# A change to a kernel

A Trainium2 kernel in Tile for eight cores. Each change is traced through the code before it is run; then its result is given, and at the end why.

## The inputs

From the reference program:

~~~python
kernel_name = 'mk_decoder_postln_d1_seqx_r4_4fc5f6'
~~~

The reference program's inputs, by name, type and shape, before any split over the cores:

~~~text
x: bfloat16 [2, 512, 1024]
ctx_4096: bfloat16 [2, 1024, 1024]
L0_attn_wq: bfloat16 [4096, 1024]
L0_attn_wk: bfloat16 [1024, 1024]
L0_attn_wv: bfloat16 [1024, 1024]
L0_attn_wo: bfloat16 [1024, 4096]
L0_xattn_x1_scale: bfloat16 [1]
L0_xattn_x1_zp: bfloat16 [1]
L0_xattn_x2_scale: bfloat16 [1]
L0_xattn_x2_zp: bfloat16 [1]
L0_ffn_w_gate: bfloat16 [2752, 1024]
L0_ffn_w_up: bfloat16 [2752, 1024]
L0_ffn_w_down: bfloat16 [1024, 2752]
~~~

## The kernel

This version passes the check below.

~~~python
import concourse.bass as bass
from concourse import mybir
from concourse.masks import make_identity
BF = mybir.dt.bfloat16
F32 = mybir.dt.float32
I16 = mybir.dt.int16
U8 = mybir.dt.uint8
ALU = mybir.AluOpType
ACTF = mybir.ActivationFunctionType
AX = mybir.AxisListType
ENG = mybir.EngineType
G8 = [list(range(8))]
ORDER = """
warm kA0 vA0 kA0e:a vA0e:a kA1 q00 kA1e:a q01 q00e:a q03 q01e:a sc q02 q03e:a u0s q02e:a u1s u0m q11 u1m u0x
kB q11e:v u1x u0n u2s kBe:v u0t u2m u3s u0y:a q13 u3m u2x q10 u1n q13e:a u2n u1t q10e:a u0p u1y:v u3x u4s vA1
u0o:v u4m u2t vA1e:a vB u2y:a u3n u4x u2p fq0:v u3t u2o:v u1p vBe:a u5s u4n u1o:a q12 u3y:a fq2:v fq5:a fq2b
u5m u3p q12e:a u4t u3o:a u7s u4y:a w013 u7m u5x w012 w011 w013e:v u7x u5n u6s w003 w011e:v w012e:a u6m u5t
w003e:a u4p u5y:a w010 u7n u6x w001 w010e:v fq5b u7t rs001 u4o:a fq0b u7y:a w002 u6n w001e:a u5p fq3:v w002e:a
u6t u5o:a fq7:v w000 u6y:a fq7b u7p fq6:v w000e:a u6p u7o:a fq6b rs000 u6o:a fq3b fq1:a w103 fq4:v w100
w103e:a fq4b fq1b w112 w100e:a w102 m0a w112e:a w113 w102e:a m0b w113e:a w101 m0c rs011 w110 w101e:a m0d m0e
w111 w110e:a w111e:a m0f m0g:a rs010 m0h m0i m1a m0j m0k m1b m1c m0l m0m m1d m0n m0o m1e m0p:a ag0 m1f m1g:a
m1h m1i g02 m1j g02s p02 m1k m1l m1m m1n m1o p02t g00 m1p:a p02g ag1 p02c p00 g00s g01 p00t p00g p00c g11 g01s
p01 g11s p11 p01t p01g p01c g12 p11t p11g p11c d001 g12s p12 d001e:a d003 p12t d002 p12g d003e:v p12c d000
d002e:a g10 d000e:a rs100 p10 g10s d013 p10t d012 p10g d013e:v p10c d011 d012e:a d010 d011e:a d112 d010e:a
d111 rs101 d112e:a d110 d111e:a d113 d110e:a d102 d113e:a d101 d102e:a d100 d101e:a f0a d103 d100e:v f0b rs110
d103e:a rs111 f0c f0d f0e f0f f1a f0g f1b f2a f1c f2b o0 f1d f2c f1e f2d f1f f2e f1g f2f f2g o1 o2
""".split()
ALL = ("core_a", "core_b", "hbm")
def input_shard_spec():
    return {
        "ctx_4096": ("core_a", None, None),
        "L0_attn_wq": (ALL, None),
        "L0_attn_wk": (ALL, None),
        "L0_attn_wv": (ALL, None),
        "L0_attn_wo": (None, ALL),
        "L0_ffn_w_gate": (ALL, None),
        "L0_ffn_w_up": (ALL, None),
        "L0_ffn_w_down": (None, ALL),
    }
def kernel(tc, ins, outs):
    nc = tc.nc
    x, ctx, out = ins["x"], ins["ctx_4096"], outs[0]
    wq, wk, wv, wo = (ins["L0_attn_" + n] for n in ("wq", "wk", "wv", "wo"))
    wg, wu, wd = (ins["L0_ffn_w_" + n] for n in ("gate", "up", "down"))
    sb = tc.sbuf_pool(name="sb", bufs=1)
    wk2 = tc.sbuf_pool(name="wk2", bufs=2)
    psS = tc.psum_pool(name="psS", bufs=2)
    psM = tc.psum_pool(name="psM", bufs=3)
    psT = tc.psum_pool(name="psT", bufs=1)
    man = tc.manual_schedule(engines={ENG.PE, ENG.DVE, ENG.Activation, ENG.SP, ENG.Pool})
    with sb as sb, wk2 as wp, psS as psS, psM as psM, psT as psT, man:
        xT = [sb.tile([128, 8, 512], BF, name=f"xT{h}", tag=f"xT{h}") for h in range(2)]
        wqT = sb.tile([128, 8, 512], BF, name="wqT")
        wkT = sb.tile([128, 8, 128], BF, name="wkT")
        wvT = sb.tile([128, 8, 128], BF, name="wvT")
        woT = sb.tile([128, 4, 1024], BF, name="woT")
        wgT = sb.tile([128, 8, 384], BF, name="wgT")
        wuT = sb.tile([128, 8, 384], BF, name="wuT")
        wdT = sb.tile([128, 3, 1024], BF, name="wdT")
        KT = sb.tile([128, 2, 512], BF, name="KT")
        V = sb.tile([128, 2, 4, 128], BF, name="V")
        cr = sb.tile([128, 8, 1024], BF, name="cr", tag="big0")
        cq = sb.tile([128, 8, 1024], BF, name="cq", tag="big1")
        xo = [sb.tile([128, 512], BF, name=f"xo{h}") for h in range(2)]
        QT = [sb.tile([128, 4, 512], BF, name=f"QT{h}") for h in range(2)]
        OT = [sb.tile([128, 4, 512], BF, name=f"OT{h}") for h in range(2)]
        red = [[sb.tile([128, 512], BF, name=f"red{i}{h}") for h in range(2)] for i in range(2)]
        part = [sb.tile([128, 4, 1024], BF, name=f"part{h}") for h in range(2)]
        x2f = [sb.tile([128, 512], F32, name=f"x2f{h}") for h in range(2)]
        allx = [None, None]
        ident = sb.tile([128, 128], BF, name="ident")
        make_identity(nc, ident[:])
        mask = sb.tile([128, 256], F32, name="mask")
        nc.gpsimd.memset(mask[:], 0.0)
        nc.gpsimd.affine_select(out=mask[:], in_=mask[:], compare_op=ALU.is_ge, fill=1e30,
                                base=128, pattern=[[-1, 256]], channel_multiplier=1)
        nc.gpsimd.affine_select(out=mask[:], in_=mask[:], compare_op=ALU.is_ge, fill=1e30,
                                base=-1, pattern=[[1, 256]], channel_multiplier=-1)
        mhalf = sb.tile([128, 1], F32, name="mhalf")
        nc.gpsimd.memset(mhalf[:], -0.5)
        ones1 = sb.tile([1, 128], F32, name="ones1")
        nc.gpsimd.memset(ones1[:], 1.0)
        eps1 = sb.tile([1, 2], F32, name="eps1")
        nc.gpsimd.memset(eps1[:], 0.0)
        nc.gpsimd.memset(eps1[:, 1:2], 1e-5)
        fold = [sb.tile([128, 128], F32, name=f"fold{h}") for h in range(2)]
        for h in range(2):
            nc.gpsimd.memset(fold[h][:], 0.0)
        for base in (0, 64, -64):
            nc.gpsimd.affine_select(out=fold[0][:], in_=fold[0][:], compare_op=ALU.not_equal, fill=0.5,
                                    base=base, pattern=[[-1, 128]], channel_multiplier=1)
        for q in range(2):
            blk = fold[1][q * 64:(q + 1) * 64, q * 64:(q + 1) * 64]
            for base in (0, 32, -32):
                nc.gpsimd.affine_select(out=blk, in_=blk, compare_op=ALU.not_equal, fill=0.5,
                                        base=base, pattern=[[-1, 64]], channel_multiplier=1)
        perm = sb.tile([128, 2, 16, 2, 2], BF, name="perm")
        nc.gpsimd.memset(perm[:], 0.0)
        for c in range(2):
            nc.gpsimd.affine_select(out=perm[:, c], in_=perm[:, c], compare_op=ALU.not_equal, fill=1.0,
                                    base=-32 * c, pattern=[[-2, 16], [-64, 2], [-1, 2]], channel_multiplier=1)
        mvB = sb.tile([128, 2], F32, name="mvB")
        nc.gpsimd.memset(mvB[:], 0.0)
        def tx(dst, src, eng=None):
            (eng or nc.sync).dma_start_transpose(out=dst, in_=src)
        def tx_x(h, b, eng=None):
            tx(xT[h][:, :, b * 256:(b + 1) * 256], x[b, h * 256:(h + 1) * 256, :], eng)
        tx(wkT[:], wk[:, :])
        tx_x(0, 0)
        tx(wvT[:], wv[:, :])
        tx_x(0, 1)
        for g in range(4):
            tx(wqT[:, :, g * 128:(g + 1) * 128], wq[g * 128:(g + 1) * 128, :])
        tx_x(1, 0)
        tx_x(1, 1)
        tx(woT[:], wo[:, :])
        for d, s in ((wgT, wg), (wuT, wu)):
            tx(d[:, :, 0:256], s[0:256, :])
            tx(d[:, :, 256:384], s[216:344, :])
        tx(wdT[:, 0:2, :], wd[:, 0:256])
        tx(wdT[:, 2:3, :], wd[:, 216:344])
        scb = sb.tile([128, 4], BF, name="scb")
        sc = sb.tile([128, 8], F32, name="sc")
        for j, n in enumerate(("x1_scale", "x1_zp", "x2_scale", "x2_zp")):
            nc.gpsimd.dma_start(out=scb[:, j:j + 1], in_=ins["L0_xattn_" + n][:].partition_broadcast(128))
        for k in range(4):
            nc.sync.dma_start(out=cr[:, 2 * k:2 * k + 2, :], in_=ctx[0, k * 256:(k + 1) * 256, :].rearrange("(a p) d -> p a d", p=128))
        pid = nc.sync.partition_id()
        xrows = x.rearrange("b t d -> (b t) d")
        own = [xrows[bass.ds(pid * 64 + (pid // 4) * 256 + h * 256, 64), :] for h in range(2)]
        for c in range(2):
            nc.sync.dma_start(out=xo[0][c * 64:(c + 1) * 64, :], in_=own[0][:, c * 512:(c + 1) * 512])
        for q in range(2):
            for c in range(2):
                nc.sync.dma_start(out=xo[1][q * 64 + c * 32:q * 64 + c * 32 + 32, :],
                                  in_=own[1][:, c * 512:(c + 1) * 512].rearrange("(i s u) d -> s i u d", s=2, u=2)[q])
        nc.gpsimd.memset(wdT[0:40, 2, :], 0.0)
        def mm512():
            return psM.tile([128, 512], F32, name="mm")
        def ev(eng, dst, src, mul=None):
            if eng == "a":
                if mul is None:
                    nc.scalar.copy(out=dst, in_=src)
                else:
                    nc.scalar.mul(out=dst, in_=src, mul=mul)
            elif mul is None:
                nc.vector.tensor_copy(dst, src)
            else:
                nc.vector.tensor_scalar(out=dst, in0=src, scalar1=mul, scalar2=None, op0=ALU.mult)
        ops = {}
        def op(name, fn):
            ops[name] = fn
        R = {}
        def scalars():
            nc.vector.tensor_copy(sc[:, 0:4], scb[:])
            nc.vector.reciprocal(sc[:, 4:5], sc[:, 0:1])
            nc.vector.reciprocal(sc[:, 5:6], sc[:, 2:3])
            nc.vector.tensor_tensor(out=sc[:, 6:7], in0=sc[:, 0:1], in1=sc[:, 2:3], op=ALU.mult)
        op("sc", scalars)
        def fq_x(k, eng):
            v = wp.tile([128, 1024], I16 if eng == "a" else U8, name="fqv", bufs=3)
            R["fq", k] = v, eng
            if eng == "a":
                nc.scalar.activation(out=v[:], in_=cr[:, k, :], func=ACTF.Relu, scale=sc[:, 5:6], bias=sc[:, 3:4])
            else:
                nc.vector.tensor_scalar(out=v[:], in0=cr[:, k, :], scalar1=sc[:, 5:6], scalar2=sc[:, 3:4], op0=ALU.mult, op1=ALU.add)
        def fq_b(k):
            v, eng = R["fq", k]
            if eng == "a":
                nc.vector.tensor_scalar(out=cq[:, k, :], in0=v[:], scalar1=255.0, scalar2=sc[:, 3:4], op0=ALU.min, op1=ALU.subtract)
            else:
                nc.vector.tensor_scalar(out=cq[:, k, :], in0=v[:], scalar1=sc[:, 3:4], scalar2=None, op0=ALU.subtract)
        for k in range(8):
            op(f"fq{k}", lambda eng, k=k: fq_x(k, eng))
            op(f"fq{k}b", lambda k=k: fq_b(k))
        warm = sb.tile([128, 512], BF, name="warm")
        nc.vector.memset(warm[:], 0.0)
        def warmup():
            ps = mm512()
            for i in range(10):
                nc.tensor.matmul(ps[:], warm[:, 0:128], warm[:], start=True, stop=True)
        op("warm", warmup)
        def kproj(n, h, b0, nb):
            o, N = b0 * 256, nb * 256
            ps = R[n] = mm512()
            for k in range(8):
                nc.tensor.matmul(ps[:, 0:N], wkT[:, k, :], xT[h][:, k, o:o + N], start=k == 0, stop=k == 7)
        def kproj_e(n, h, b0, nb, eng):
            ev(eng, KT[:, b0:b0 + nb, h * 256:(h + 1) * 256], R[n][:, 0:nb * 256].rearrange("p (b t) -> p b t", t=256))
        def vproj(n, h, b0, nb):
            ps = R[n] = mm512()
            for j in range(2 * nb):
                o = (b0 * 2 + j) * 128
                for k in range(8):
                    nc.tensor.matmul(ps[:, j * 128:(j + 1) * 128], xT[h][:, k, o:o + 128],
                                     wvT[:, k, :], start=k == 0, stop=k == 7)
        def vproj_e(n, h, b0, nb, eng):
            ev(eng, V[:, b0:b0 + nb, 2 * h:2 * h + 2, :], R[n][:, 0:256 * nb].rearrange("p (b t n) -> p b t n", t=2, n=128))
        for s, h, b0, nb in (("A0", 0, 0, 1), ("A1", 0, 1, 1), ("B", 1, 0, 2)):
            op("k" + s, lambda a=("k" + s, h, b0, nb): kproj(*a))
            op("k" + s + "e", lambda eng, a=("k" + s, h, b0, nb): kproj_e(*a, eng))
            op("v" + s, lambda a=("v" + s, h, b0, nb): vproj(*a))
            op("v" + s + "e", lambda eng, a=("v" + s, h, b0, nb): vproj_e(*a, eng))
        def qproj(h, g):
            ps = R["q", h, g] = mm512()
            for k in range(8):
                nc.tensor.matmul(ps[:], wqT[:, k, g * 128:(g + 1) * 128], xT[h][:, k, :], start=k == 0, stop=k == 7)
        def qproj_e(h, g, eng):
            ev(eng, QT[h][:, g, :], R["q", h, g][:], -128.0 ** -0.5)
        for h in range(2):
            for g in range(4):
                op(f"q{h}{g}", lambda h=h, g=g: qproj(h, g))
                op(f"q{h}{g}e", lambda eng, h=h, g=g: qproj_e(h, g, eng))
        class Unit:
            def __init__(self, h, b, gp):
                self.h, self.b, self.gp = h, b, gp
                self.m0 = [128 if 2 * h + qh == 0 else 0 for qh in range(2)]
            def s1(self):
                h, b, gp = self.h, self.b, self.gp
                S = self.S = psS.tile([128, 4, 256], F32, name="S")
                for qh in range(2):
                    m0, qb = self.m0[qh], 2 * h + qh
                    for g in range(2):
                        nc.tensor.matmul(S[:, 2 * qh + g, m0:256], QT[h][:, 2 * gp + g, b * 256 + qh * 128:b * 256 + qh * 128 + 128],
                                         KT[:, b, qb * 128 - 128 + m0:qb * 128 + 128], start=True, stop=True, skip_group_check=True)
            def max(self):
                nm = self.nm = wp.tile([128, 4], F32, name="nm", bufs=6)
                for g in range(4):
                    v = self.S[:, g, self.m0[g // 2]:256]
                    nc.vector.tensor_tensor_reduce(out=v, in0=v, in1=mask[:, self.m0[g // 2]:256], scale=1.0, scalar=3e38,
                                                   op0=ALU.add, op1=ALU.min, accum_out=nm[:, g:g + 1])
            def exp(self):
                P = self.P = wp.tile([128, 4, 256], BF, name="P")
                sm = self.sm = wp.tile([128, 4], F32, name="sm", bufs=6)
                for g in range(4):
                    m = self.m0[g // 2]
                    nc.scalar.activation(out=P[:, g, m:256], in_=self.S[:, g, m:256], func=ACTF.Exp, bias=self.nm[:, g:g + 1],
                                         scale=-1.0, accum_out=sm[:, g:g + 1])
            def norm(self):
                P = self.P
                rs = wp.tile([128, 4], F32, name="rs", bufs=6)
                nc.vector.reciprocal(rs[:], self.sm[:])
                for g in range(4):
                    m = self.m0[g // 2]
                    nc.vector.tensor_scalar(out=P[:, g, m:256], in0=P[:, g, m:256], scalar1=rs[:, g:g + 1], scalar2=None, op0=ALU.mult)
            def tr(self):
                P, m0 = self.P, self.m0
                PTp = self.PTp = psT.tile([128, 2, 4, 128], BF, name="pt")
                for n in (1, 0):
                    for g in range(4):
                        if n * 128 >= m0[g // 2]:
                            nc.tensor.transpose(PTp[:, n, g, :], P[:, g, n * 128:(n + 1) * 128], ident[:])
            def tr_e(self, eng):
                PT, PTp = wp.tile([128, 2, 4, 128], BF, name="PTs"), self.PTp
                self.PT = PT
                if self.h == 0:
                    ev(eng, PT[:, 1], PTp[:, 1])
                    ev(eng, PT[:, 0, 2:4], PTp[:, 0, 2:4])
                else:
                    ev(eng, PT[:], PTp[:])
            def pv(self):
                h, b, gp = self.h, self.b, self.gp
                po = self.po = mm512()
                for qh in range(2):
                    qb = 2 * h + qh
                    ns = [n for n in range(2) if n * 128 >= self.m0[qh]]
                    for n in ns:
                        nc.tensor.matmul(po[:, qh * 256:(qh + 1) * 256], V[:, b, qb - 1 + n, :],
                                         self.PT[:, n, 2 * qh:2 * qh + 2, :].rearrange("p g q -> p (g q)"),
                                         start=n == ns[0], stop=n == 1)
            def pv_e(self, eng):
                h, b, gp = self.h, self.b, self.gp
                ev(eng, OT[h][:, 2 * gp:2 * gp + 2, b * 256:(b + 1) * 256].rearrange("p g (t q) -> p g t q", t=2),
                   self.po[:].rearrange("p (t g q) -> p g t q", t=2, g=2))
        for i, (h, gp, b) in enumerate((h, gp, b) for h in range(2) for gp in range(2) for b in range(2)):
            u = Unit(h, b, gp)
            for s, f in zip("smxntypo", (u.s1, u.max, u.exp, u.norm, u.tr, u.tr_e, u.pv, u.pv_e)):
                op(f"u{i}{s}", f)
        def tsel(ap, t):
            return ap.rearrange("p (j t) -> p j t", t=4)[:, :, t]
        turn = [0]
        def coll(**kw):
            turn[0] += 1
            return tc.collective(replica_groups=G8, sems=1, stream=f"s{turn[0] % 3}", **kw)
        def rs_piece(i, h, c):
            if h == 0:
                pieces = [(part[h][:, :, c * 512:(c + 1) * 512], red[i][h][c * 64:(c + 1) * 64, :])]
            else:
                pieces = [(part[h][:, 2 * c:2 * c + 2, d * 512:(d + 1) * 512], red[i][h][c * 64 + d * 32:c * 64 + d * 32 + 32, :])
                          for d in range(2)]
            srcs, dsts = [p[0] for p in pieces], [p[1] for p in pieces]
            with coll(shared_outs=dsts, shared_ins=srcs) as cc:
                (s,) = cc.sems
                inc = 0
                for src, dst in pieces:
                    inc += cc.remote_dma_broadcast_einops(dst, src, remote_sem=s, reduce="R (S i) t d -> S (i t) d", op=ALU.add, sizes={"S": 8})
                cc.wait_inc(s, inc, acquire=dsts, acquire_for_writing=srcs)
        def proj(n, h, lhs, rhsT, nk, c, t):
            ps = R[n] = mm512()
            for k in range(nk):
                nc.tensor.matmul(ps[:], tsel(lhs[:, k, :], t), rhsT[:, k, c * 512:(c + 1) * 512], start=k == 0, stop=k == nk - 1)
        def proj_e(n, h, c, t, eng, mul=None):
            ev(eng, part[h][:, t, c * 512:(c + 1) * 512], R[n][:], mul)
        for h in range(2):
            for c in range(2):
                for t in range(4):
                    n = f"w{h}{c}{t}"
                    op(n, lambda n=n, h=h, c=c, t=t: proj(n, h, OT[h], woT, 4, c, t))
                    op(n + "e", lambda eng, n=n, h=h, c=c, t=t: proj_e(n, h, c, t, eng))
                    n = f"d{h}{c}{t}"
                    op(n, lambda n=n, h=h, c=c, t=t: proj(n, h, inter[h], wdT, 3, c, t))
                    op(n + "e", lambda eng, n=n, h=h, c=c, t=t: proj_e(n, h, c, t, eng, 128.0))
                for i in range(2):
                    op(f"rs{i}{h}{c}", lambda i=i, h=h, c=c: rs_piece(i, h, c))
        class LN:
            def __init__(self, h, sub=None):
                self.h, self.sub = h, sub
                self.r = slice(0, 128) if sub is None else slice(sub * 64, sub * 64 + 64)
            def stats(self, y):
                self.y, r = y, self.r
                st = wp.tile([128, 6], F32, name="st", bufs=4)
                nc.vector.bn_stats(st[r], y)
                self.mv = wp.tile([128, 2], F32, name="mv", bufs=4) if self.sub is None else mvB
                nc.vector.bn_aggr(self.mv[r], st[r])
            def fold(self):
                fp, r = mm512(), self.r
                self.fp = fp[r, 0:2]
                kw = {} if self.sub is None else dict(tile_position=(0, self.sub * 64), skip_group_check=True)
                nc.tensor.matmul(self.fp, ones1[:, r], eps1[:], start=True, stop=False, **kw)
                nc.tensor.matmul(self.fp, fold[self.h][:, r], self.mv[:], start=False, stop=True, **kw)
            def var(self):
                mv, fp, r = self.mv, self.fp, self.r
                ms = self.ms = wp.tile([128, 4], F32, name="ms", bufs=4)
                nc.vector.tensor_tensor(out=ms[r, 0:1], in0=mv[r, 0:1], in1=fp[:, 0:1], op=ALU.subtract)
                nc.vector.scalar_tensor_tensor(out=ms[r, 1:2], in0=ms[r, 0:1], scalar=ms[r, 0:1], in1=fp[:, 1:2], op0=ALU.mult, op1=ALU.add)
                nc.vector.tensor_copy(ms[r, 3:4], fp[:, 0:1])
            def pow(self):
                r = self.r
                nc.gpsimd.tensor_tensor(out=self.ms[r, 2:3], in0=self.ms[r, 1:2], in1=mhalf[r], op=ALU.pow)
            def norm(self, dst):
                r = self.r
                nc.vector.tensor_scalar(out=dst, in0=self.y, scalar1=self.ms[r, 3:4], scalar2=self.ms[r, 2:3], op0=ALU.subtract, op1=ALU.mult)
        def gather(dst, src):
            with coll(shared_outs=[dst]) as cc:
                (s,) = cc.sems
                inc = cc.remote_dma_broadcast_einops(dst, src, remote_sem=s, repeat="R p f -> S p R f")
                cc.wait_inc(s, inc, acquire=[dst])
        def transp(src):
            tp = psT.tile([128, 4, 128], BF, name="pt")
            for k in range(4):
                nc.tensor.transpose(tp[:, k, :], src[:, k * 128:(k + 1) * 128], ident[:])
            return tp
        class Mid:
            def __init__(self, h):
                self.h, self.l1, self.l2 = h, LN(h), LN(h)
            def a(self):
                h = self.h
                y = wp.tile([128, 512], F32, name="y")
                nc.vector.tensor_tensor(out=y[:], in0=red[0][h][:], in1=xo[h][:], op=ALU.add)
                self.l1.stats(y[:])
            def b(self):
                self.l1.fold()
            def c(self):
                self.l1.var()
            def d(self):
                self.l1.pow()
            def e(self):
                x1 = self.x1 = wp.tile([128, 512], F32, name="x1")
                self.l1.norm(x1[:])
                v = wp.tile([128, 512], U8, name="fqw")
                q1 = self.q1 = wp.tile([128, 512], BF, name="q1")
                nc.vector.tensor_scalar(out=v[:], in0=x1[:], scalar1=sc[:, 4:5], scalar2=sc[:, 1:2], op0=ALU.mult, op1=ALU.add)
                nc.vector.tensor_scalar(out=q1[:], in0=v[:], scalar1=sc[:, 1:2], scalar2=None, op0=ALU.subtract)
            def f(self):
                self.tp = transp(self.q1)
            def g(self, eng):
                self.q1T = wp.tile([128, 4, 128], BF, name="q1T")
                ev(eng, self.q1T[:], self.tp[:])
            def h_(self):
                ps = self.ps = mm512()
                n = 64 if self.h == 0 else 32
                for kk in range(8):
                    for q in range(self.h + 1):
                        o = q * 64 + (kk // 4) * n
                        for c in range(2):
                            p = q * 64 + c * n
                            nc.tensor.matmul(ps[p:p + n, :], self.q1T[:, kk % 4, o:o + n], cq[:, kk, c * 512:(c + 1) * 512],
                                             start=kk == 0, stop=kk == 7, tile_position=(0, p), skip_group_check=True)
            def i(self):
                y2 = wp.tile([128, 512], F32, name="y")
                nc.vector.scalar_tensor_tensor(out=y2[:], in0=self.ps[:], scalar=sc[:, 6:7], in1=self.x1[:], op0=ALU.mult, op1=ALU.add)
                self.l2.stats(y2[:])
            def j(self):
                self.l2.fold()
            def k(self):
                self.l2.var()
            def l(self):
                self.l2.pow()
            def m(self):
                self.x2b = wp.tile([128, 512], BF, name="x2b")
                self.l2.norm(self.x2b[:])
            def n(self):
                self.l2.norm(x2f[self.h][:])
            def o(self):
                if self.h == 0:
                    self.tp = transp(self.x2b)
                else:
                    tp = self.tp = psT.tile([128, 4, 128], F32, name="pt")
                    for k in range(4):
                        nc.tensor.matmul(tp[:, k, :], self.x2b[:, k * 128:(k + 1) * 128],
                                         perm[:].rearrange("p c i s u -> p (c i s u)"), start=True, stop=True)
            def p(self, eng):
                self.x2T = wp.tile([128, 512], BF, name="x2T")
                ev(eng, self.x2T[:], self.tp[:].rearrange("p k c -> p (k c)"))
            def q(self):
                h = self.h
                allx[h] = sb.tile([128, 8, 512], BF, name=f"allx{h}", tag=f"xT{h}")
                gather(allx[h][:], self.x2T[:])
        for h in range(2):
            m = Mid(h)
            for s, f in zip("abcdefghijklmnop", (m.a, m.b, m.c, m.d, m.e, m.f, m.g, m.h_, m.i, m.j, m.k, m.l, m.m, m.n, m.o, m.p)):
                op(f"m{h}{s}", f)
            op(f"ag{h}", m.q)
        def trunc_sign(v, r=slice(0, 128)):
            sg = wp.tile([128, 512], BF, name="sg")
            nc.scalar.activation(out=sg[r], in_=v, func=ACTF.Sign)
            return sg[r]
        def trunc_clip(dst, v, sg, r=slice(0, 128)):
            w = wp.tile([128, 512], I16, name="tw")
            nc.vector.scalar_tensor_tensor(out=w[r], in0=sg, scalar=-(0.5 - 2.0 ** -16), in1=v, op0=ALU.mult, op1=ALU.add)
            nc.vector.tensor_scalar(out=dst, in0=w[r], scalar1=-128.0, scalar2=127.0, op0=ALU.max, op1=ALU.min)
        inter = [None, None]
        class FFN:
            def __init__(self, h, it):
                self.h, self.it = h, it
            def mm(self, w, ps):
                for kk in range(8):
                    o = (kk % 4) * 128 + (kk // 4) * 64
                    nc.tensor.matmul(ps, w[:, kk, self.it * 128:(self.it + 1) * 128], allx[self.h][:, :, o:o + 64],
                                     start=kk == 0, stop=kk == 7, skip_group_check=True)
            def g(self):
                S = psS.tile([128, 4, 256], F32, name="S")
                self.pg = S[:, 0:2, :].rearrange("p a b -> p (a b)")
                self.pu = S[:, 2:4, :].rearrange("p a b -> p (a b)")
                self.mm(wgT, self.pg)
            def gs(self):
                self.sil = wp.tile([128, 512], F32, name="sil")
                nc.scalar.activation(out=self.sil[:], in_=self.pg, func=ACTF.Silu, scale=1.0 / 128.0)
            def p(self):
                self.mm(wuT, self.pu)
            def pt(self):
                if inter[self.h] is None:
                    inter[self.h] = wp.tile([128, 3, 512], BF, name="inter")
                self.v = wp.tile([128, 512], F32, name="vv")
                nc.vector.tensor_tensor(out=self.v[:], in0=self.sil[:], in1=self.pu, op=ALU.mult)
            def pg_(self):
                self.sg = trunc_sign(self.v[:])
            def pc(self):
                trunc_clip(inter[self.h][:, self.it, :], self.v[:], self.sg)
        for h in range(2):
            for it in range(3):
                f = FFN(h, it)
                for s, fn in ((f"g{h}{it}", f.g), (f"g{h}{it}s", f.gs), (f"p{h}{it}", f.p),
                              (f"p{h}{it}t", f.pt), (f"p{h}{it}g", f.pg_), (f"p{h}{it}c", f.pc)):
                    op(s, fn)
        fos = [None, None]
        class Fin:
            def __init__(self, h, sub=None):
                self.h, self.sub, self.l = h, sub, LN(h, sub)
                self.r = self.l.r
            def a(self):
                self.sg = trunc_sign(red[1][self.h][self.r, :], self.r)
            def b(self):
                h, r = self.h, self.r
                dq = wp.tile([128, 512], BF, name="dq")
                trunc_clip(dq[r], red[1][h][r, :], self.sg, r)
                y = wp.tile([128, 512], F32, name="y")
                nc.vector.tensor_tensor(out=y[r], in0=x2f[h][r], in1=dq[r], op=ALU.add)
                self.l.stats(y[r])
            def c(self):
                self.l.fold()
            def d(self):
                self.l.var()
            def e(self):
                self.l.pow()
            def f(self):
                ob = wp.tile([128, 512], BF, name="ob")
                self.ob = ob[self.r]
                self.l.norm(self.ob)
            def g(self):
                h = self.h
                if fos[h] is None:
                    fos[h] = sb.tile([128, 8, 512], BF, name=f"fo{h}", tag=f"big{h}")
                gather(fos[h][self.r], self.ob)
            def out(self):
                h, fo = self.h, fos[self.h]
                for b in range(2):
                    for c in range(2):
                        dst = out[b, h * 256:(h + 1) * 256, c * 512:(c + 1) * 512]
                        src = fo[:, b * 4:(b + 1) * 4, :]
                        if h == 0:
                            nc.sync.dma_start(out=dst.rearrange("(j t) d -> t j d", t=64), in_=src[c * 64:(c + 1) * 64])
                        else:
                            p = self.sub * 64 + c * 32
                            for u in range(2):
                                (nc.sync, nc.scalar)[u].dma_start(
                                    out=dst.rearrange("(j i s u) d -> s u i j d", j=4, s=2, u=2)[self.sub, u],
                                    in_=src[p:p + 32].rearrange("(i u) j d -> u i j d", u=2)[u])
        fins = {}
        for k, h, sub in (("0", 0, None), ("1", 1, 0), ("2", 1, 1)):
            f = fins[k] = Fin(h, sub)
            for s, fn in zip("abcdefg", (f.a, f.b, f.c, f.d, f.e, f.f, f.g)):
                op(f"f{k}{s}", fn)
            op(f"o{k}", f.out)
        for n in ORDER:
            name, _, eng = n.partition(":")
            if eng:
                ops[name](eng)
            else:
                ops[name]()
~~~

## The check

Each version is built for the chip and then run in the instruction-level simulator with its race detector on. The run must end, and the outputs must be finite and agree with the reference within bounds. A version can fail by a data race, a semaphore race, a deadlock, NaN or inf, wrong values, a read of memory that it has not written, or a refusal by the build. The simulator fills memory that was never written with NaN and refuses most reads of bytes that still belong to an earlier tile. Tile gives a tile its slot at its first write; tiles of one tag take their slots in the order in which the code first writes them, while other ready work may be reordered; a deadlock over slots is found when the kernel is built.

## Change 1, to the kernel above

~~~diff
--- before.py
+++ after.py
@@ -98,7 +98,7 @@
         nc.gpsimd.memset(perm[:], 0.0)
         for c in range(2):
             nc.gpsimd.affine_select(out=perm[:, c], in_=perm[:, c], compare_op=ALU.not_equal, fill=1.0,
-                                    base=-32 * c, pattern=[[-2, 16], [-64, 2], [-1, 2]], channel_multiplier=1)
+                                    base=-64 * c, pattern=[[-2, 16], [-32, 2], [-1, 2]], channel_multiplier=1)
         mvB = sb.tile([128, 2], F32, name="mvB")
         nc.gpsimd.memset(mvB[:], 0.0)
         def tx(dst, src, eng=None):
@@ -127,13 +127,10 @@
             nc.sync.dma_start(out=cr[:, 2 * k:2 * k + 2, :], in_=ctx[0, k * 256:(k + 1) * 256, :].rearrange("(a p) d -> p a d", p=128))
         pid = nc.sync.partition_id()
         xrows = x.rearrange("b t d -> (b t) d")
-        own = [xrows[bass.ds(pid * 64 + (pid // 4) * 256 + h * 256, 64), :] for h in range(2)]
-        for c in range(2):
-            nc.sync.dma_start(out=xo[0][c * 64:(c + 1) * 64, :], in_=own[0][:, c * 512:(c + 1) * 512])
-        for q in range(2):
+        for h in range(2):
             for c in range(2):
-                nc.sync.dma_start(out=xo[1][q * 64 + c * 32:q * 64 + c * 32 + 32, :],
-                                  in_=own[1][:, c * 512:(c + 1) * 512].rearrange("(i s u) d -> s i u d", s=2, u=2)[q])
+                nc.sync.dma_start(out=xo[h][c * 64:(c + 1) * 64, :],
+                                  in_=xrows[bass.ds(pid * 64 + (pid // 4) * 256 + h * 256, 64), c * 512:(c + 1) * 512])
         nc.gpsimd.memset(wdT[0:40, 2, :], 0.0)
         def mm512():
             return psM.tile([128, 512], F32, name="mm")
@@ -283,7 +280,7 @@
             turn[0] += 1
             return tc.collective(replica_groups=G8, sems=1, stream=f"s{turn[0] % 3}", **kw)
         def rs_piece(i, h, c):
-            if h == 0:
+            if h == 0 or i == 0:
                 pieces = [(part[h][:, :, c * 512:(c + 1) * 512], red[i][h][c * 64:(c + 1) * 64, :])]
             else:
                 pieces = [(part[h][:, 2 * c:2 * c + 2, d * 512:(d + 1) * 512], red[i][h][c * 64 + d * 32:c * 64 + d * 32 + 32, :])
@@ -327,7 +324,7 @@
                 self.fp = fp[r, 0:2]
                 kw = {} if self.sub is None else dict(tile_position=(0, self.sub * 64), skip_group_check=True)
                 nc.tensor.matmul(self.fp, ones1[:, r], eps1[:], start=True, stop=False, **kw)
-                nc.tensor.matmul(self.fp, fold[self.h][:, r], self.mv[:], start=False, stop=True, **kw)
+                nc.tensor.matmul(self.fp, fold[0 if self.sub is None else 1][:, r], self.mv[:], start=False, stop=True, **kw)
             def var(self):
                 mv, fp, r = self.mv, self.fp, self.r
                 ms = self.ms = wp.tile([128, 4], F32, name="ms", bufs=4)
@@ -378,14 +375,12 @@
                 ev(eng, self.q1T[:], self.tp[:])
             def h_(self):
                 ps = self.ps = mm512()
-                n = 64 if self.h == 0 else 32
                 for kk in range(8):
-                    for q in range(self.h + 1):
-                        o = q * 64 + (kk // 4) * n
-                        for c in range(2):
-                            p = q * 64 + c * n
-                            nc.tensor.matmul(ps[p:p + n, :], self.q1T[:, kk % 4, o:o + n], cq[:, kk, c * 512:(c + 1) * 512],
-                                             start=kk == 0, stop=kk == 7, tile_position=(0, p), skip_group_check=True)
+                    o = (kk // 4) * 64
+                    for c in range(2):
+                        p = c * 64
+                        nc.tensor.matmul(ps[p:p + 64, :], self.q1T[:, kk % 4, o:o + 64], cq[:, kk, c * 512:(c + 1) * 512],
+                                         start=kk == 0, stop=kk == 7, tile_position=(0, p), skip_group_check=True)
             def i(self):
                 y2 = wp.tile([128, 512], F32, name="y")
                 nc.vector.scalar_tensor_tensor(out=y2[:], in0=self.ps[:], scalar=sc[:, 6:7], in1=self.x1[:], op0=ALU.mult, op1=ALU.add)
@@ -400,7 +395,14 @@
                 self.x2b = wp.tile([128, 512], BF, name="x2b")
                 self.l2.norm(self.x2b[:])
             def n(self):
-                self.l2.norm(x2f[self.h][:])
+                if self.h == 0:
+                    self.l2.norm(x2f[0][:])
+                    return
+                y, ms = self.l2.y, self.l2.ms
+                for c in range(2):
+                    for q in range(2):
+                        i, o = slice(c * 64 + q * 32, c * 64 + q * 32 + 32), slice(q * 64 + c * 32, q * 64 + c * 32 + 32)
+                        nc.vector.tensor_scalar(out=x2f[1][o], in0=y[i], scalar1=ms[i, 3:4], scalar2=ms[i, 2:3], op0=ALU.subtract, op1=ALU.mult)
             def o(self):
                 if self.h == 0:
                     self.tp = transp(self.x2b)
@@ -494,18 +496,12 @@
                 gather(fos[h][self.r], self.ob)
             def out(self):
                 h, fo = self.h, fos[self.h]
+                n, p0, sub = (64, 0, 0) if h == 0 else (32, self.sub * 64, self.sub)
                 for b in range(2):
                     for c in range(2):
-                        dst = out[b, h * 256:(h + 1) * 256, c * 512:(c + 1) * 512]
-                        src = fo[:, b * 4:(b + 1) * 4, :]
-                        if h == 0:
-                            nc.sync.dma_start(out=dst.rearrange("(j t) d -> t j d", t=64), in_=src[c * 64:(c + 1) * 64])
-                        else:
-                            p = self.sub * 64 + c * 32
-                            for u in range(2):
-                                (nc.sync, nc.scalar)[u].dma_start(
-                                    out=dst.rearrange("(j i s u) d -> s u i j d", j=4, s=2, u=2)[self.sub, u],
-                                    in_=src[p:p + 32].rearrange("(i u) j d -> u i j d", u=2)[u])
+                        eng = nc.sync if c == 0 or h == 0 else nc.scalar
+                        dst = out[b, h * 256:(h + 1) * 256, c * 512:(c + 1) * 512].rearrange("(j s t) d -> s t j d", j=4, t=n)[sub]
+                        eng.dma_start(out=dst, in_=fo[p0 + c * n:p0 + (c + 1) * n, b * 4:(b + 1) * 4, :])
         fins = {}
         for k, h, sub in (("0", 0, None), ("1", 1, 0), ("2", 1, 1)):
             f = fins[k] = Fin(h, sub)
~~~

### Trace

1. The hunks, in order.
 - `perm`: base becomes `-64 * c`, middle step `-32`. Same [128, 2, 16, 2, 2] tile.
 - `xo`: both halves load as `xo[h][c*64:(c+1)*64]` in natural token order.
 - `rs_piece`: the condition becomes `h == 0 or i == 0`, so `i=0, h=1` takes the one-piece branch (`part[1]`, `red[0][1]`, `inc`).
 - `LN.fold`: `fold[0]` for every LN without a `sub`.
 - `Mid.h_`: two 64-row blocks for both halves, PSUM tag `mm`.
 - `Mid.n`: four 32-partition vector instructions write `x2f[1]`.
 - `Fin.out`: new output view and issuing engine.
 - `ORDER` is in no hunk.

2. `perm`. The fill lands where p = 64c + 2i + 32s + u, in column c*64 + 4i + 2s + u. For c=0, i=0, s=1, u=0, row 32 goes to column 2; the last, c=1, i=15, s=1, u=1, takes row 127 to column 127. Each column gets one row and each row one column. Row 64c + t is token t, column half c, after the new `xo`. So token t = 32s + 2i + u goes to column 4i + 2s + u on every core. This is a token reorder before the FFN, to be matched on the way out.

3. `xo`. Does the row order match what is added to it? `Mid.a` adds `red[0][1]` to `xo[1]`. Under the new branch, `"R (S i) t d -> S (i t) d"` gives row c*64 + 4i + t. `tsel` picks columns 4j + t of `OT[1]`, so that row is token 4i + t, natural order. The layouts agree.

4. `rs_piece`, by layout: source `part[1][:, :, c*512:(c+1)*512]` is [128, 4, 512]; destination is 64 rows by 512 per core, 16 × 4 = 64. Shapes agree, and `inc` comes from one call and is waited on whole.

5. `rs_piece`, by timing: who has written the source when the collective is issued? Old `rs011` (i=0, h=1, c=1) read `part[1][:, 2:4, :]`, both 512-column halves: the bytes of `w102e`, `w103e`, `w112e`, `w113e`. New `rs011` reads `part[1][:, 0:4, 512:1024]`: the bytes of `w110e`, `w111e`, `w112e`, `w113e`, through `proj_e`: `ev(eng, part[h][:, t, c * 512:(c + 1) * 512], R[n][:], mul)`.

6. The order in the unchanged list: `w103 w100 w103e:a ... w112 w100e:a w102 m0a w112e:a w113 w102e:a m0b w113e:a w101 m0c rs011 w110 w101e:a m0d m0e w111 w110e:a w111e:a m0f m0g:a rs010`. Before `rs011` the evictions of h=1 are w103e, w100e, w112e, w102e, w113e. That covered the old source in full. Of the new source, t=2 and t=3 are written; t=0 and t=1 are not, since even matmul `w110` comes after `rs011`.

7. Could another write fill `part[1][:, 0:2, 512:1024]` first? `part1` is its own tag in the pool with bufs=1, with no memset. Its writers are `w1..e` and `d1..e`, and `d112e` and the rest of the `d1` evictions come much later. So 2 × 512 bf16 columns per partition have no writer before `rs011`.

8. Could the schedule move `w110e` ahead of the collective? The code traces `rs011` first. A write traced after a read of the same bytes is ordered behind it (Tile tracks RAW, WAR and WAW in traced order), and `acquire_for_writing=srcs` hands the source back for writing only after the wait. The read therefore precedes the write on every schedule, and the add into `red[0][1][64:128]` takes unwritten bytes for token slots t=0 and t=1.

9. `rs010` (c=0) reads `part[1][:, :, 0:512]`: w100e, w101e, w102e, w103e, all before it. That one closes. The h=0 pieces already used this form: `rs001` follows w013e, w011e, w012e and w010e; `rs000` follows w003e, w001e, w002e and w000e.

10. `fold`. With rows c*64 + t, one token's two halves lie 64 apart. `fold[0]` holds 0.5 at distances 0 and ±64, so it averages the right pair for `Mid(1)`. `Fin` with `sub` keeps `fold[1]`, distances 0 and ±32 inside a 64 block, matching the row s*64 + d*32 layout of `red[1][1]`. Closed.

11. `Mid.h_`. `q1T[:, kk % 4, o:o+64]`, with o = 0 for kk 0..3 and 64 for kk 4..7, selects model-dimension half kk//4 for 64 tokens. Outputs at partitions 0 and 64 with `tile_position=(0, p)` are column tiles in different quadrants. The Trainium skill's PSUM page makes the zero region a bank times the written quadrants, so the two groups' `start` flags do not clear each other. Closed.

12. `Mid.n`. For c=0, q=1, input partitions 32:64 go to output 64:96; for c=1, q=0, input 64:96 goes to 32:64. `y[i]` and the `ms[i]` scalars start in one quadrant, so no pair of mismatched inputs arises; only the output moves, by whole quadrants. The four outputs cover all 128 rows of `x2f[1]`. Token 32q + r lands at row q*64 + c*32 + r. `red[1][1]` has row s*64 + d*32 + 2i + u for FFN column 4i + 2s + u, which step 2 maps to token 32s + 2i + u. They match. `ms[:, 2:4]` is filled by `m1k` and `m1l` before `m1n`. Closed.

13. `Fin.out`. For h=1, `"(j s t) d -> s t j d"` with j=4, t=32 picks token 64j + 32*sub + t, shape [32, 4, 512]; the source `fo[sub*64 + c*32 : +32, b*4:(b+1)*4, :]` has the same shape and tokens. For h=0, s is 1 and t is 64. Writes to `out` are disjoint. Closed.

14. Weighing. The layout rewrite is consistent from `xo` to `out`. The fault is certain on every schedule: widening `rs011` along t and narrowing it along columns changed which evictions it needs, and the unchanged `ORDER` issues it ahead of `w110e` and `w111e`. The first thing met is the collective's read of half its source, memory never written. If that read were let through, the NaN fill would carry through `red[0][1]`, but the read is earlier than the spread. Forecast: a read of unwritten memory.

Verdict before the run: it reads memory that it has not written, or goes out of bounds (chance of passing: 3 in 100).

### Result

The version produced NaN or inf.

~~~text
concourse.bass_interp.WorkerFailure: Worker process crashed during simulation: 1 (exit code 1), 2 (exit code 1), 3 (exit code 1), 4 (exit code 1), 7 (exit code 1), 8 (exit code 1)
Worker 1 raised bass_rust.NonfiniteError: red01_131 has 16384 nan elements, 25%
(The other workers' errors are in this exception's `raised`, and on stderr.)
~~~

## Trying a fix

Steps 5 to 8 found this fault. The message's red01_131 is red[0][1]; its 16384 elements, 25% of 128 × 512, are 32 rows by 512 columns: slots t=0 and t=1 of c=1. The repair must issue rs011 after w110e and w111e.

~~~diff
--- before.py
+++ after.py
@@ -18,6 +18,6 @@
 w003e:a u4p u5y:a w010 u7n u6x w001 w010e:v fq5b u7t rs001 u4o:a fq0b u7y:a w002 u6n w001e:a u5p fq3:v w002e:a
 u6t u5o:a fq7:v w000 u6y:a fq7b u7p fq6:v w000e:a u6p u7o:a fq6b rs000 u6o:a fq3b fq1:a w103 fq4:v w100
-w103e:a fq4b fq1b w112 w100e:a w102 m0a w112e:a w113 w102e:a m0b w113e:a w101 m0c rs011 w110 w101e:a m0d m0e
-w111 w110e:a w111e:a m0f m0g:a rs010 m0h m0i m1a m0j m0k m1b m1c m0l m0m m1d m0n m0o m1e m0p:a ag0 m1f m1g:a
+w103e:a fq4b fq1b w112 w100e:a w102 m0a w112e:a w113 w102e:a m0b w113e:a w101 m0c w110 w101e:a m0d m0e
+w111 w110e:a w111e:a rs011 m0f m0g:a rs010 m0h m0i m1a m0j m0k m1b m1c m0l m0m m1d m0n m0o m1e m0p:a ag0 m1f m1g:a
 m1h m1i g02 m1j g02s p02 m1k m1l m1m m1n m1o p02t g00 m1p:a p02g ag1 p02c p00 g00s g01 p00t p00g p00c g11 g01s
 p01 g11s p11 p01t p01g p01c g12 p11t p11g p11c d001 g12s p12 d001e:a d003 p12t d002 p12g d003e:v p12c d000
~~~

All four evictions of c=1 now precede rs011, and those of c=0 already precede rs010. The collectives keep their mutual order and streams, and no tile is added or first written in another order. The rs1 pieces keep their old form and coverage. What remains is a fault the NaN hid, in the cross-quadrant x2f writes or the token layout; both recount cleanly, so a pass is likely. Chance of passing: 90 in 100.

The patched version passed the check.

The pass confirms that issuing `rs011` after `w110e:a` and `w111e:a` cures the fault, with every hunk of the change kept; the patched version was not run on a chip. No other collective needs moving: `rs010` already followed its four evictions, and the remaining pieces keep their slices and their places. The layout hunks passed together, so none is proven alone.

## Why change 1 failed

The rule, from the code: a collective must be issued after every eviction whose data it is to read from its source slice, since Tile orders a later write behind the read and cannot turn the two round. Before the change the c=1 piece of h=1 took slots t=2 and t=3 in both column halves, and `w102e`, `w103e`, `w112e` and `w113e` all stood before `rs011`. The list's order suits that slice. The new slice also needs `w110e` and `w111e`, which stood after `rs011`. With `reduce=` each core pulls its rows from all eight cores' `part[1]` and adds them, so the unwritten slots went straight into the sum in `red[0][1]`.

On a chip the run is harmed too (not run): the code sums leftover SBUF bytes in place of two projection tiles' partial sums, so values would be wrong.

The trace in hindsight. The forecast was right about the cause; the form differs: the run reported NaN in `red01`, not a refused read. Steps 5 to 8 decide it and hold: the new source's writers, the evictions before `rs011`, and no earlier writer. One false step: 14, in "Forecast: a read of unwritten memory". The read does come first, as the step says, but it was let through, and what was reported is the NaN it left in `red01`, as the step's own "If that read were let through" clause described. The layout steps 2, 3 and 10 to 13 were left in place by the patched version, whose only difference is `ORDER`, so its pass supports them together. The trace named no second fault, and none showed.

To carry over. When a collective's source slice changes shape, list the evictions that write the data it is to read from the new slice and check that each stands before the collective in the hand-written issue order.
